# A change to a kernel

A Trainium2 kernel in Tile for eight cores. Each change is traced through the code before it is run; then its result is given, and at the end why.

## The inputs

From the reference program:

~~~python
kernel_name = 'mk_xattn_ffn_d1_seqx_r8_d7d099'
_drawn_inputs = setup_float32
def setup_float32(seed: int=0):
    np.random.seed(seed)
    _w = jnp.asarray
    def _rec_inputs():
        import jax
        import jax.numpy as jnp
        _rk = jax.random.key(0)
        x = 7.22e-05 + 1 * jax.random.normal(jax.random.fold_in(_rk, 1), (64, 64, 256), jnp.float32)
        _lenS = 64 - jax.random.randint(jax.random.fold_in(_rk, 7), (64,), 0, max(1, 64 // 4) + 1, jnp.int32)
        _lenS2 = 64 - jax.random.randint(jax.random.fold_in(_rk, 8), (64,), 0, max(1, 64 // 4) + 1, jnp.int32)
        _ctx_512P = jax.random.normal(jax.random.fold_in(_rk, 11), (64, 16, 64), jnp.float32)
        _ctx_512c = jax.random.dirichlet(jax.random.fold_in(_rk, 511), 0.3 * jnp.ones((16,), jnp.float32), (64, 64))
        _ctx_512t = jnp.einsum('bsk,bkd->bsd', _ctx_512c, _ctx_512P)
        _ctx_512t = _ctx_512t * jax.lax.rsqrt(jnp.mean(jnp.square(_ctx_512t)) + 1e-12) * 0.953939
        ctx_512 = -0.000514642 + 1.00011 * (_ctx_512t + 0.3 * jax.random.normal(jax.random.fold_in(_rk, 611), (64, 64, 64), jnp.float32))
        return (x, ctx_512)
    x, ctx_512 = _rec_inputs()
    def _L0_xattn_setup():
        import jax, jax.numpy as jnp
        import numpy as np
        B, S, E = (2, 256, 256)
        QH, KVH = (32, 8)
        D = E // QH
        G = QH // KVH
        DROPOUT = 1.0
        key = jax.random.key(0)
        k1, k2, k3 = jax.random.split(key, 3)
        q = jax.random.normal(k1, (B, S, E), dtype=jnp.float32)
        k = jax.random.normal(k2, (B, S, E // G), dtype=jnp.float32)
        v = jax.random.normal(k3, (B, S, E // G), dtype=jnp.float32)
        return {'q': q, 'k': k, 'v': v}
    _L0_xattn_all = _L0_xattn_setup()
    _L0_xattn_in = {k: v for k, v in _L0_xattn_all.items() if k in ()}
    del _L0_xattn_all
    def _L0_ffn_setup():
        import jax, jax.numpy as jnp
        import numpy as np
        HIDDEN = 256
        INTER = 96
        N_EXPERTS = 32
        TOP_K = 8
        key = jax.random.key(0)
        k = jax.random.split(key, 5)
        s = 1.0 / np.sqrt(HIDDEN)
        return {'hidden_states': jax.random.normal(k[0], (1, 128, HIDDEN), jnp.float32), 'gate_w': jax.random.normal(k[1], (HIDDEN, N_EXPERTS), jnp.float32) * s, 'w_gate': jax.random.normal(k[2], (N_EXPERTS, HIDDEN, INTER), jnp.float32) * s, 'w_up': jax.random.normal(k[3], (N_EXPERTS, HIDDEN, INTER), jnp.float32) * s, 'w_down': jax.random.normal(k[4], (N_EXPERTS, INTER, HIDDEN), jnp.float32) * (1.0 / np.sqrt(INTER))}
    _L0_ffn_all = _L0_ffn_setup()
    _L0_ffn_in = {k: v for k, v in _L0_ffn_all.items() if k in ('gate_w', 'w_gate', 'w_up', 'w_down')}
    del _L0_ffn_all
    return {'x': x, 'ctx_512': ctx_512, 'L0_ffn_gate_w': _L0_ffn_in['gate_w'], 'L0_ffn_w_gate': _L0_ffn_in['w_gate'], 'L0_ffn_w_up': _L0_ffn_in['w_up'], 'L0_ffn_w_down': _L0_ffn_in['w_down']}
def setup_float32(seed=0):
    import zlib
    import numpy as np
    out = dict(_drawn_inputs(seed))
    spreads = {}
    factors = {}
    for name, (base, spread) in spreads.items():
        noise = np.random.default_rng([zlib.crc32(name.encode()), seed]).standard_normal(out[name].shape)
        drawn = base * np.exp(spread * noise) if base else spread * noise
        out[name] = jnp.asarray(drawn.astype(out[name].dtype))
    for name, factor in factors.items():
        out[name] = (out[name] * factor).astype(out[name].dtype)
    return out
def setup_inputs():
    return {k: jnp.asarray(v).astype(jnp.bfloat16) for k, v in setup_float32(0).items()}
~~~

## The kernel

This version passes the check below. Lines that stand in the diff are not repeated here, as marked.

~~~python
import numpy as np
import ml_dtypes
import concourse.bass as bass
from concourse import mybir
F32 = mybir.dt.float32
BF16 = mybir.dt.bfloat16
# ... lines 7 to 12 stand in the diff
CAP = 2048
# ... lines 14 to 31 stand in the diff
    x, ctx = ins["x"], ins["ctx_512"]
    gw_d, wg_d, wu_d, wd_d = (ins["L0_ffn_gate_w"], ins["L0_ffn_w_gate"],
                              ins["L0_ffn_w_up"], ins["L0_ffn_w_down"])
# ... lines 35 to 106 stand in the diff
            nc.vector.bn_aggr(mv[:], s6[:])
            ve = st.tile([128, 1], F32, name="ve")
# ... lines 109 to 176 stand in the diff
                    for c in range(2):
# ... lines 178 to 300 stand in the diff
~~~

## The check

Each version is built for the chip and then run in the instruction-level simulator with its race detector on. The run must end, and the outputs must be finite and agree with the reference within bounds. A version can fail by a data race, a semaphore race, a deadlock, NaN or inf, wrong values, a read of memory that it has not written, or a refusal by the build. The simulator fills memory that was never written with NaN and refuses most reads of bytes that still belong to an earlier tile. Tile gives a tile its slot at its first write; tiles of one tag take their slots in the order in which the code first writes them, while other ready work may be reordered; a deadlock over slots is found when the kernel is built. The race detector takes semaphore waits and drains, with what follows from them, as order. Queue order serves between TensorE's matmuls and transposes, except in the row-tile case below; on another engine it does not order a compute instruction's write after an earlier compute instruction's read, whatever the distance. It also counts as data races, when nothing orders them, two engines on one PSUM bank and 32-partition quadrant, reads included; two matmuls from different row tiles of one tiling mode into one bank and quadrant; and two Pool instructions in which different Q7 cores both read or both write the same 16 partitions, the cores being counted from each operand's start partition. A wait on an engine's compute instruction covers its earlier compute instructions. Most reads of SBUF or PSUM bytes last written under another tensor's name are refused, padding included.

## Change 1, to the kernel above

~~~diff
--- before.py
+++ after.py
@@ -7,6 +7,7 @@
 ALU = mybir.AluOpType
 ACTF = mybir.ActivationFunctionType
 AX = mybir.AxisListType
+ENG = mybir.EngineType
 NC = 8
 NT = 4
 E = 32
@@ -14,18 +15,25 @@
 SCALE = 1.0 / float(np.sqrt(8.0))
 def input_shard_spec():
     ax = ("core_a", "core_b", "hbm")
-    return {"x": (ax, None, None), "ctx_512": (ax, None, None)}
+    return {
+        "L0_ffn_w_gate": (ax, None, None),
+        "L0_ffn_w_up": (ax, None, None),
+        "L0_ffn_w_down": (ax, None, None),
+    }
 def _consts():
     ident = np.eye(128, dtype=np.float32)
     upper = np.triu(np.ones((128, 128), np.float32), 1)
     ones = np.ones((128, 128), np.float32)
+    mall = np.zeros((128, 128), np.float32)
+    mall[::16, :] = 1.0
+    before = np.zeros((128, 8), np.float32)
+    for r in range(8):
+        before[16 * r, r + 1:] = 1.0
     selh = np.zeros((128, 16, 2, 64), np.float32)
     for p in range(128):
         h = p % 32
         selh[p, h // 2, h % 2, :] = 1.0
-    tbl = np.zeros((128, 16), np.float32)
-    tbl[:, :8] = 1.0
-    a = np.concatenate([ident, upper, ones, selh.reshape(128, 2048), tbl], 1)
+    a = np.concatenate([ident, selh.reshape(128, 2048), upper, ones, mall, before], 1)
     return a.astype(ml_dtypes.bfloat16)
 def kernel(tc, ins, outs):
     nc = tc.nc
@@ -35,72 +43,67 @@
     out = outs[0]
     cdram = nc.inline_tensor(_consts(), name="kconsts")
     groups = [list(range(8))]
-    pid = nc.vector.partition_id()
+    pid_sp = nc.sync.partition_id()
     with (
         tc.sbuf_pool(name="big", bufs=1) as big,
         tc.sbuf_pool(name="work", bufs=2) as work,
-        tc.sbuf_pool(name="st", bufs=2) as st,
+        tc.sbuf_pool(name="st", bufs=4) as st,
+        tc.psum_pool(name="ps", bufs=7) as ps,
+        tc.psum_pool(name="pacc", bufs=1) as pacc,
     ):
         xs = big.tile([128, NT, 256], BF16, name="xs")
-        xv = x[:, :, :].rearrange("(t two) s f -> (two s) t f", two=2)
-        for t in range(NT):
-            nc.sync.dma_start(out=xs[:, t, :], in_=xv[:, t, :])
         cs = big.tile([128, NT, 64], BF16, name="cs")
-        nc.scalar.dma_start(out=cs[:], in_=ctx[:, :, :].rearrange("(t two) s f -> (two s) t f", two=2))
-        con = big.tile([128, 128 * 3 + 2048 + 16], BF16, name="con")
-        nc.scalar.dma_start(out=con[:, 0:128], in_=cdram[:, 0:128])
-        cv = big.tile([128, 8, 64], BF16, name="cv")
-        cvv = ctx[:, :, :].rearrange("b s f -> s b f")
-        nc.scalar.dma_start(out=cv[0:64], in_=cvv)
-        nc.scalar.dma_start(out=cv[64:128], in_=cvv)
-        nc.scalar.dma_start(out=con[:, 128:], in_=cdram[:, 128:])
+        cv = big.tile([128, NT, 2, 64], BF16, name="cv")
+        NCON = 128 + 2048 + 384 + 8
+        con = big.tile([128, NCON], BF16, name="con")
         ident = con[:, 0:128]
-        upper = con[:, 128:256]
-        ones = con[:, 256:384]
-        selh = con[:, 384:384 + 2048].rearrange("p (h c) -> p h c", h=16)
-        tblc = con[:, 384 + 2048:]
+        selh = con[:, 128:128 + 2048].rearrange("p (h c) -> p h c", h=16)
+        upper = con[:, 2176:2304]
+        ones = con[:, 2304:2432]
+        mall = con[:, 2432:2560]
+        before = con[:, 2560:2568]
         gw = big.tile([128, 2, E], BF16, name="gw")
-        nc.sync.dma_start(out=gw[:], in_=gw_d[:, :].rearrange("(p j) e -> p j e", j=2))
-        wgr = big.tile([128, E, 2, 96], BF16, name="wgr")
-        wur = big.tile([128, E, 2, 96], BF16, name="wur")
-        wg = big.tile([128, 8, 2, 3, 128], BF16, name="wg")
-        wu = big.tile([128, 8, 2, 3, 128], BF16, name="wu")
-        wd = big.tile([128, 8, 3, 256], BF16, name="wd")
-        for q in range(8):
-            es = slice(4 * q, 4 * q + 4)
-            nc.sync.dma_start(out=wgr[:, es].rearrange("p e j i -> p e (j i)"),
-                              in_=wg_d[es, :, :].rearrange("e (p j) i -> p e (j i)", j=2))
-            nc.sync.dma_start(out=wur[:, es].rearrange("p e j i -> p e (j i)"),
-                              in_=wu_d[es, :, :].rearrange("e (p j) i -> p e (j i)", j=2))
-        for el in range(4):
-            for m in range(3):
-                nc.sync.dma_start(
-                    out=wd[32 * el:32 * el + 32, :, m, :],
-                    in_=wd_d[:, :, :].rearrange("(q el) (m i) h -> el m i q h", el=4, m=3)[el, m])
+        wgr = big.tile([128, 4, 2, 96], BF16, name="wgr")
+        wur = big.tile([128, 4, 2, 96], BF16, name="wur")
+        wds = big.tile([128, 3, 256], BF16, name="wds")
+        snd = [big.tile([128, 2, 2, 128], BF16, name=f"snd{m}") for m in range(3)]
+        wgu = [big.tile([128, NC, 2, 2, 128], BF16, name=f"wgu{m}") for m in range(3)]
+        wd = big.tile([128, NC, 3, 256], BF16, name="wd")
+        cz = big.tile([128, 4, NT, 8, 4, 8], BF16, name="cz")
+        vb = big.tile([128, 8, 8, 2, 9], BF16, name="vb")
         mhalf = big.tile([128, 1], F32, name="mhalf")
-        nc.gpsimd.memset(mhalf[:], -0.5)
-        cz = big.tile([128, NT, 4, 8, 4, 8], BF16, name="cz")
-        nc.vector.memset(cz[:], 0.0)
-        vb = big.tile([128, 8, 8, 2, 9], BF16, name="vb")
-        nc.gpsimd.memset(vb[:], 0.0)
-        nc.gpsimd.memset(vb[0:64, :, :, 0, 8:9], 1.0)
-        nc.gpsimd.memset(vb[64:128, :, :, 1, 8:9], 1.0)
-        for t in range(NT):
-            for g in range(4):
-                nc.gpsimd.tensor_copy(cz[:, t, g, :, g, :], cs[:, t, :].rearrange("p (k d) -> p k d", k=8))
-        nc.gpsimd.tensor_copy(vb[0:64, :, :, 0, 0:8], cv[0:64].rearrange("p b (k d) -> p b k d", k=8))
-        nc.gpsimd.tensor_copy(vb[64:128, :, :, 1, 0:8], cv[64:128].rearrange("p b (k d) -> p b k d", k=8))
-        for q in range(8):
-            for raw, w in ((wgr, wg), (wur, wu)):
-                for j in range(2):
-                    nc.gpsimd.tensor_copy(w[:, q, j].rearrange("p m (e i) -> p e m i", e=4),
-                                          raw[:, 4 * q:4 * q + 4, j, :].rearrange("p e (m i) -> p e m i", m=3))
+        mpid = big.tile([128, 128], BF16, name="mpid")
         x1 = big.tile([128, NT, 256], F32, name="x1")
         xT = big.tile([128, 2, 512], BF16, name="xT")
-        h = big.tile([128, 8, 3, 512], BF16, name="h")
-        wbc = big.tile([128, 8, 512], BF16, name="wbc")
-        lg = big.tile([128, NT, E], F32, name="lg")
-        def layernorm(src, dst):
+        h = big.tile([128, 3, NC, 512], BF16, name="h")
+        wbc = big.tile([128, NC, 512], BF16, name="wbc")
+        mk = big.tile([128, NT, E], BF16, name="mk")
+        wgt = big.tile([128, NT, E], F32, name="wgt")
+        fin = [big.tile([128, NC, 256], BF16, name=f"fin{t}") for t in range(NT)]
+        rcnt = [big.tile([128, E], BF16, name=f"rcnt{i}") for i in range(3)]
+        xv = x[:, :, :].rearrange("(t r two) s f -> r (two s) t f", t=NT, two=2)
+        cvw = ctx[:, :, :].rearrange("(t r two) s f -> r (two s) t f", t=NT, two=2)
+        cvv = ctx[:, :, :].rearrange("(t r two) s f -> r s t two f", t=NT, two=2)
+        nc.scalar.dma_start(out=con[:, 0:128], in_=cdram[:, 0:128])
+        nc.scalar.dma_start(out=wgr[:].rearrange("p e j i -> p e (j i)"),
+                            in_=wg_d[:, :, :].rearrange("e (p j) i -> p e (j i)", j=2))
+        nc.scalar.dma_start(out=wur[:].rearrange("p e j i -> p e (j i)"),
+                            in_=wu_d[:, :, :].rearrange("e (p j) i -> p e (j i)", j=2))
+        nc.sync.dma_start(out=xs[:, 0:1], in_=xv[bass.ds(pid_sp, 1), :, 0:1, :].rearrange("a p t f -> (a p) t f"))
+        nc.sync.dma_start(out=cs[:], in_=cvw[bass.ds(pid_sp, 1)].rearrange("a p t f -> (a p) t f"))
+        nc.sync.dma_start(out=xs[:, 1:4], in_=xv[bass.ds(pid_sp, 1), :, 1:4, :].rearrange("a p t f -> (a p) t f"))
+        nc.scalar.dma_start(out=con[:, 128:NCON], in_=cdram[:, 128:NCON])
+        for k in range(2):
+            for t in range(NT):
+                nc.sync.dma_start(out=cv[64 * k:64 * k + 64, t],
+                                  in_=cvv[bass.ds(pid_sp, 1), :, t].rearrange("a s two f -> (a s) two f"))
+        nc.sync.dma_start(out=gw[:], in_=gw_d[:, :].rearrange("(p j) e -> p j e", j=2))
+        for el in range(4):
+            nc.scalar.dma_start(out=wds[32 * el:32 * el + 32],
+                                in_=wd_d[:, :, :].rearrange("el (m i) h -> el i m h", m=3)[el])
+        def bank(dt=F32, cols=512):
+            return ps.tile([128, cols], dt, name="bk", tag="bk")
+        def ln_stats(src):
             s6 = st.tile([128, 6], F32, name="s6")
             nc.vector.bn_stats(s6[:], src)
             mv = st.tile([128, 2], F32, name="mv")
@@ -109,68 +112,96 @@
             nc.vector.tensor_scalar(out=ve[:], in0=mv[:, 1:2], scalar1=1e-5, scalar2=None, op0=ALU.add)
             rs = st.tile([128, 1], F32, name="rs")
             nc.gpsimd.tensor_tensor(out=rs[:], in0=ve[:], in1=mhalf[:], op=ALU.pow)
-            nc.vector.tensor_scalar(out=dst, in0=src, scalar1=mv[:, 0:1], scalar2=rs[:],
+            return mv, rs
+        def ln_apply(dst, src, s):
+            nc.vector.tensor_scalar(out=dst, in0=src, scalar1=s[0][:, 0:1], scalar2=s[1][:],
                                     op0=ALU.subtract, op1=ALU.mult)
         with (
-            tc.psum_pool(name="ap", bufs=4) as ap,
-            tc.psum_pool(name="gp", bufs=4) as gp,
+            tc.collective(replica_groups=groups, sems=11,
+                          shared_outs=[w[:] for w in wgu] + [wd[:]] + [f[:] for f in fin] + [r[:] for r in rcnt]) as cc,
+            tc.manual_schedule(engines={ENG.PE, ENG.DVE, ENG.Activation, ENG.Pool}),
         ):
-            def bank(dt=F32, cols=512):
-                return ap.tile([128, cols], dt, name="bk", tag="bk")
-            def attention(t):
-                xn = work.tile([128, 256], BF16, name="xn")
-                layernorm(xs[:, t, :], xn[:])
+            sem = list(cc.sems)
+            def send(dst, src, pat):
+                s = sem.pop(0)
+                inc = cc.remote_dma_broadcast_einops(dst, src, remote_sem=s, repeat=pat)
+                return lambda: cc.wait_inc(s, inc, acquire=[dst])
+            A = [dict() for _ in range(NT)]
+            def czcopy(t0, t1):
+                for g in range(4):
+                    nc.vector.tensor_copy(cz[:, g, t0:t1, :, g, :].rearrange("p t k d -> p (t k) d"),
+                                          cs[:, t0:t1, :].rearrange("p t (k d) -> p (t k) d", k=8))
+            def K(t):
                 kps = bank(BF16, 1024)
-                kv4 = kps[:].rearrange("p (c b g n) -> p c b g n", c=2, b=2, g=4)
+                kv = kps[:].rearrange("p (c b g n) -> p c b g n", c=2, b=2, g=4)
                 for c in range(2):
                     for g in range(4):
-                        nc.tensor.transpose(kv4[:, c, :, g, :],
-                                            cz[:, t, g, 4 * c:4 * c + 4].rearrange("p k g d -> p (k g d)"), ident)
-                KB = work.tile([128, 2, 2, 4, 64], BF16, name="KB")
+                        nc.tensor.transpose(kv[:, c, :, g, :],
+                                            cz[:, g, t, 4 * c:4 * c + 4].rearrange("p k g d -> p (k g d)"), ident)
+                KB = big.tile([128, 2, 2, 4, 64], BF16, name=f"KB{t}")
                 nc.scalar.copy(KB[:].rearrange("p c b g n -> p (c b g n)"), kps[:])
+                A[t]["KB"] = KB
+            def L(t):
+                xn = work.tile([128, 256], BF16, name="xn")
+                ln_apply(xn[:], xs[:, t, :], A[t]["s"])
                 qps = bank(BF16, 1024)
                 for c in range(2):
                     nc.tensor.transpose(qps[:, c * 128:c * 128 + 128], xn[:, c * 128:c * 128 + 128], ident)
-                qT = work.tile([128, 2, 128], BF16, name="qT")
+                qT = big.tile([128, 2, 128], BF16, name=f"qT{t}")
                 nc.scalar.copy(qT[:].rearrange("p c n -> p (c n)"), qps[:, 0:256])
+                A[t]["qT"] = qT
+            def Smm(t):
+                qT, KB = A[t]["qT"], A[t]["KB"]
                 sc = [bank() for _ in range(4)]
                 for c in range(2):
                     for b in range(2):
                         for r in range(4):
                             rr = slice(32 * r, 32 * r + 32)
-                            nc.tensor.matmul(sc[r][64 * b:64 * b + 64, 256 * c:256 * c + 256].rearrange("p (g n) -> p g n", g=4),
-                                             lhsT=qT[rr, c, 64 * b:64 * b + 64], rhs=KB[rr, c, b],
+                            nc.tensor.matmul(sc[r][64 * b:64 * b + 64, 256 * c:256 * c + 256],
+                                             lhsT=qT[rr, c, 64 * b:64 * b + 64],
+                                             rhs=KB[rr, c, b].rearrange("p g n -> p (g n)"),
                                              start=True, stop=True, tile_position=(32 * r, 64 * b))
-                nm = work.tile([128, 2, 4, 4], BF16, name="nm")
-                for r in range(4):
-                    nc.vector.tensor_reduce(out=nm[:, :, r, :], in_=sc[r][:].rearrange("p (c g n) -> p c g n", c=2, g=4),
+                A[t]["sc"] = sc
+                A[t]["nm"] = work.tile([128, 2, 4, 4], BF16, name="nm")
+            def Sred(t, rs):
+                for r in rs:
+                    nc.vector.tensor_reduce(out=A[t]["nm"][:, :, r, :],
+                                            in_=A[t]["sc"][r][:].rearrange("p (c g n) -> p c g n", c=2, g=4),
                                             axis=AX.X, op=ALU.max, negate=True)
+            def Sm(t):
                 nmr = work.tile([128, 4, 32], BF16, name="nmr")
-                nc.vector.tensor_copy(nmr[:], nm[:].rearrange("p c r g -> p (c r g)").unsqueeze(1).broadcast_to([128, 4, 32]))
+                nc.vector.tensor_copy(nmr[:], A[t]["nm"][:].rearrange("p c r g -> p (c r g)").unsqueeze(1).broadcast_to([128, 4, 32]))
                 mps = bank(BF16, 1024)
                 nc.tensor.transpose(mps[:, 0:128], nmr[:].rearrange("p r h -> p (r h)"), ident)
                 mT = work.tile([128, 128], BF16, name="mT")
                 nc.scalar.copy(mT[:], mps[:, 0:128])
-                st_ = [bank() for _ in range(4)]
+                A[t]["mT"] = mT
+            def T(t):
+                qT, KB, mT = A[t]["qT"], A[t]["KB"], A[t]["mT"]
+                sb = [bank() for _ in range(4)]
                 for b in range(2):
                     for c in range(2):
                         for j in range(2):
                             o = ((b * 2 + c) * 2 + j) * 64
                             for r in range(4):
                                 rr = slice(32 * r, 32 * r + 32)
-                                nc.tensor.matmul(st_[r][:, o:o + 64], lhsT=KB[rr, c, b, 2 * j:2 * j + 2, :].rearrange("p g n -> p (g n)"),
+                                nc.tensor.matmul(sb[r][:, o:o + 64],
+                                                 lhsT=KB[rr, c, b, 2 * j:2 * j + 2, :].rearrange("p g n -> p (g n)"),
                                                  rhs=qT[rr, c, 64 * b:64 * b + 64], start=True, stop=False,
                                                  tile_position=(32 * r, 0))
                             for r in range(4):
                                 rr = slice(32 * r, 32 * r + 32)
-                                nc.tensor.matmul(st_[r][:, o:o + 64], lhsT=selh[rr, 8 * c + 2 * r + j, :],
+                                nc.tensor.matmul(sb[r][:, o:o + 64], lhsT=selh[rr, 8 * c + 2 * r + j, :],
                                                  rhs=mT[rr, 64 * b:64 * b + 64], start=False, stop=True,
                                                  tile_position=(32 * r, 0))
-                P = []
+                A[t]["sb"] = sb
+            def X(t):
+                A[t]["P"] = []
                 for r in range(4):
                     pr = work.tile([128, 2, 2, 2, 64], BF16, name=f"P{r}")
-                    nc.scalar.activation(pr[:].rearrange("p b c j n -> p (b c j n)"), st_[r][:], ACTF.Exp, scale=SCALE)
-                    P.append(pr)
+                    nc.scalar.activation(pr[:].rearrange("p b c j n -> p (b c j n)"), A[t]["sb"][r][:], ACTF.Exp, scale=SCALE)
+                    A[t]["P"].append(pr)
+            def Vmm(t):
                 av = bank()
                 avv = av[:, 0:288].rearrange("p (h n) -> p h n", n=18)
                 for r in range(4):
@@ -178,123 +209,253 @@
                         for j in range(2):
                             for b in range(2):
                                 nc.tensor.matmul(avv[64 * b:64 * b + 64, 8 * c + 2 * r + j, :],
-                                                 lhsT=P[r][:, b, c, j, :],
+                                                 lhsT=A[t]["P"][r][:, b, c, j, :],
                                                  rhs=vb[:, 2 * t + b, 4 * c + r].rearrange("p g n -> p (g n)"),
                                                  start=True, stop=True, tile_position=(0, 64 * b))
-                avh = av[:, 0:288].rearrange("p (h n) -> p h n", n=9)
+                A[t]["av"] = av
+            def Vnorm(t):
+                avh = A[t]["av"][:, 0:288].rearrange("p (h n) -> p h n", n=9)
                 rc = st.tile([128, 32], F32, name="rc")
                 nc.vector.reciprocal(rc[:], avh[:, :, 8])
                 at = work.tile([128, 32, 8], F32, name="at")
                 nc.vector.tensor_tensor(out=at[:], in0=avh[:, :, 0:8], in1=rc[:].unsqueeze(2).broadcast_to([128, 32, 8]), op=ALU.mult)
                 nc.vector.tensor_tensor(out=x1[:, t, :], in0=at[:].rearrange("p h d -> p (h d)"), in1=xs[:, t, :], op=ALU.add)
+                A[t]["s2"] = ln_stats(x1[:, t, :])
+            def Vx(t):
                 xn2 = work.tile([128, 256], BF16, name="xn2")
-                layernorm(x1[:, t, :], xn2[:])
+                ln_apply(xn2[:], x1[:, t, :], A[t]["s2"])
                 tps = bank(BF16, 1024)
                 for j in range(2):
                     nc.tensor.transpose(tps[:, j * 128:j * 128 + 128], xn2[:].rearrange("p (a j) -> p j a", j=2)[:, j, :], ident)
                 nc.scalar.copy(xT[:, :, 128 * t:128 * t + 128], tps[:, 0:256].rearrange("p (j n) -> p j n", j=2))
+            def Lg(t):
                 lps = bank()
                 for j in range(2):
                     nc.tensor.matmul(lps[:, 0:E], lhsT=xT[:, j, 128 * t:128 * t + 128], rhs=gw[:, j, :],
                                      start=(j == 0), stop=(j == 1))
-                nc.vector.tensor_copy(lg[:, t, :], lps[:, 0:E])
-            def ffn1(half, steps):
-                ts_ = slice(256 * half, 256 * half + 256)
-                for s in steps:
-                    g = gp.tile([128, 512], F32, name="gu", tag="gu")
-                    u = gp.tile([128, 512], F32, name="gu", tag="gu")
-                    for w, ps in ((wg, g), (wu, u)):
-                        for k in range(2):
-                            q, m = divmod(2 * s + k, 3)
-                            for j in range(2):
-                                nc.tensor.matmul(ps[:, 256 * k:256 * k + 256],
-                                                 lhsT=w[:, q, j, m],
-                                                 rhs=xT[:, j, ts_], start=(j == 0), stop=(j == 1))
-                    sg = work.tile([128, 512], BF16, name="sg")
-                    nc.scalar.activation(sg[:], g[:], ACTF.Silu)
-                    hv = h[:].rearrange("p q m n -> p (q m) n")[:, 2 * s:2 * s + 2, ts_]
-                    nc.vector.tensor_tensor(out=hv, in0=sg[:].rearrange("p (k n) -> p k n", k=2),
-                                            in1=u[:].rearrange("p (k n) -> p k n", k=2), op=ALU.mult)
-            for t in range(4):
-                attention(t)
-            mk = big.tile([128, NT, E], BF16, name="mk")
-            wgt = big.tile([128, NT, E], F32, name="wgt")
-            for t in range(NT):
+                l = lps[:, 0:E]
                 t8 = st.tile([128, 8], F32, name="t8")
-                nc.vector.max(out=t8[:], in_=lg[:, t, :])
+                nc.vector.max(out=t8[:], in_=l)
+                d = st.tile([128, E], F32, name="d")
+                nc.vector.tensor_scalar(out=d[:], in0=l, scalar1=t8[:, 0:1], scalar2=None, op0=ALU.subtract)
                 z = st.tile([128, E], F32, name="z")
-                nc.vector.match_replace(out=z[:], in_to_replace=t8[:], in_values=lg[:, t, :], imm_value=-3.0e38)
-                nc.vector.tensor_tensor(out=mk[:, t, :], in0=z[:], in1=lg[:, t, :], op=ALU.not_equal)
-                nmx = st.tile([128, 1], F32, name="nmx")
-                nc.vector.tensor_scalar(out=nmx[:], in0=t8[:, 0:1], scalar1=-1.0, scalar2=None, op0=ALU.mult)
-                ex = st.tile([128, E], F32, name="ex")
-                nc.scalar.activation(ex[:], lg[:, t, :], ACTF.Exp, bias=nmx[:])
+                nc.vector.match_replace(out=z[:], in_to_replace=t8[:], in_values=l, imm_value=-3.0e38)
+                nc.vector.tensor_tensor(out=mk[:, t, :], in0=z[:], in1=l, op=ALU.not_equal)
+                th = st.tile([128, E], F32, name="th")
+                nc.scalar.activation(th[:], d[:], ACTF.Tanh, scale=0.5)
+                A[t]["th"] = th
+            def Wt(t):
+                th = A[t]["th"]
+                om = st.tile([128, E], F32, name="om")
+                nc.vector.tensor_scalar(out=om[:], in0=th[:], scalar1=-1.0, scalar2=1.0, op0=ALU.mult, op1=ALU.add)
+                nc.vector.reciprocal(om[:], om[:])
                 pm = st.tile([128, E], F32, name="pm")
+                nc.vector.scalar_tensor_tensor(out=pm[:], in0=th[:], scalar=1.0, in1=om[:], op0=ALU.add, op1=ALU.mult)
+                pk = st.tile([128, E], F32, name="pk")
                 den = st.tile([128, 1], F32, name="den")
-                nc.vector.scalar_tensor_tensor(out=pm[:], in0=ex[:], scalar=1.0, in1=mk[:, t, :], op0=ALU.mult, op1=ALU.mult, accum_out=den[:])
+                nc.vector.scalar_tensor_tensor(out=pk[:], in0=pm[:], scalar=1.0, in1=mk[:, t, :], op0=ALU.mult, op1=ALU.mult, accum_out=den[:])
                 rd = st.tile([128, 1], F32, name="rd")
                 nc.vector.reciprocal(rd[:], den[:])
-                nc.vector.tensor_scalar(out=wgt[:, t, :], in0=pm[:], scalar1=rd[:], scalar2=None, op0=ALU.mult)
-            cps = bank()
-            for t in range(NT):
-                nc.tensor.matmul(cps[:, 0:E], lhsT=ones, rhs=mk[:, t, :], start=(t == 0), stop=(t == NT - 1))
-            cnt = big.tile([128, E], F32, name="cnt")
-            nc.vector.tensor_copy(cnt[:], cps[:, 0:E])
-            allc = big.tile([128, NC, E], F32, name="allc")
-            with tc.collective(replica_groups=groups, shared_outs=[allc[:]], sems=1) as cc:
-                inc = cc.remote_dma_broadcast_einops(allc[:], cnt[:], remote_sem=cc.sems[0], repeat="R p f -> S p R f")
-                cc.wait_inc(cc.sems[0], inc, acquire=[allc[:]])
-            for s in range(12):
-                ffn1(0, [s])
-            for s in range(12):
-                ffn1(1, [s])
-            am = st.tile([128, NC, E], F32, name="am")
-            nc.vector.tensor_tensor(out=am[:], in0=allc[:], in1=tblc[:, bass.ds(8 - pid, 8)].unsqueeze(2).broadcast_to([128, NC, E]), op=ALU.mult)
-            off = st.tile([128, E], F32, name="off")
-            nc.vector.tensor_reduce(out=off[:], in_=am[:].rearrange("p r e -> p e r"), axis=AX.X, op=ALU.add)
-            pps = bank()
-            ppv = pps[:, 0:128].rearrange("p (t e) -> p t e", t=NT)
-            for t in range(NT):
-                for t2 in range(t):
-                    nc.tensor.matmul(ppv[:, t, :], lhsT=ones, rhs=mk[:, t2, :], start=(t2 == 0), stop=False)
-                nc.tensor.matmul(ppv[:, t, :], lhsT=upper, rhs=mk[:, t, :], start=(t == 0), stop=True)
-            pos = st.tile([128, NT, E], F32, name="pos")
-            nc.vector.tensor_tensor(out=pos[:], in0=ppv, in1=off[:].unsqueeze(1).broadcast_to([128, NT, E]), op=ALU.add)
-            wf = big.tile([128, NT, E], BF16, name="wf")
-            nc.vector.scalar_tensor_tensor(out=wf[:].rearrange("p t e -> p (t e)"), in0=pos[:].rearrange("p t e -> p (t e)"), scalar=float(CAP),
-                                           in1=wgt[:].rearrange("p t e -> p (t e)"), op0=ALU.is_lt, op1=ALU.mult)
-            wrep = big.tile([128, NT, E, 32], BF16, name="wrep")
-            nc.gpsimd.tensor_copy(wrep[:].rearrange("p t e i -> p (t e) i"),
-                                  wf[:].rearrange("p t e -> p (t e)").unsqueeze(2).broadcast_to([128, NT * E, 32]))
-            for q in range(8):
-                wps = bank()
-                for t in range(NT):
-                    nc.tensor.matmul(wps[:, 128 * t:128 * t + 128], lhsT=wrep[:, t, 4 * q:4 * q + 4, :].rearrange("p e i -> p (e i)"),
-                                     rhs=ident, start=True, stop=True)
-                nc.scalar.copy(wbc[:, q, :], wps[:])
-        hw = big.tile([128, 8, 3, 512], BF16, name="hw")
-        for half in range(2):
-            hs = slice(256 * half, 256 * half + 256)
-            for q in range(8):
-                nc.vector.tensor_tensor(out=hw[:, q, :, hs], in0=h[:, q, :, hs],
-                                        in1=wbc[:, q, hs].unsqueeze(1).broadcast_to([128, 3, 256]), op=ALU.mult)
-        fin = big.tile([128, NT, NC, 256], BF16, name="fin")
-        with (
-            tc.psum_pool(name="dp", bufs=1) as dp,
-            tc.collective(replica_groups=groups, shared_outs=[fin[:]], sems=NT) as cc,
-        ):
-            for t in range(NT):
-                acc = dp.tile([128, 256], F32, name=f"acc{t}")
+                wo = wgt[:, t, :]
+                if t < 2:
+                    wf = st.tile([128, E], BF16, name="wf")
+                    A[t]["wf"] = wf
+                    wo = wf[:]
+                nc.vector.tensor_scalar(out=wo, in0=pk[:], scalar1=rd[:], scalar2=None, op0=ALU.mult)
+            waits = {}
+            def Cnt(i):
+                cps = bank()
+                tl = [0, 1] if i == 0 else [i + 1]
+                for k, t in enumerate(tl):
+                    nc.tensor.matmul(cps[:, 0:E], lhsT=ones, rhs=mk[:, t, :], start=(k == 0), stop=(k == len(tl) - 1))
+                cn = st.tile([128, E], BF16, name="cn")
+                nc.scalar.copy(cn[:], cps[:, 0:E])
+                waits[i] = send(rcnt[i][:], cn[0:16, :], "R p f -> S (R p) f")
+            def Pos(t):
+                waits[t - 1]()
+                pp = bank()
+                po = pp[:, 0:E]
+                nc.tensor.matmul(po, lhsT=upper, rhs=mk[:, t, :], start=True, stop=False)
+                nc.tensor.matmul(po, lhsT=mall, rhs=rcnt[0][:], start=False, stop=False)
+                if t == 3:
+                    nc.tensor.matmul(po, lhsT=mall, rhs=rcnt[1][:], start=False, stop=False)
+                nc.tensor.matmul(po, lhsT=mpid[:], rhs=rcnt[t - 1][:], start=False, stop=True)
+                wf = st.tile([128, E], BF16, name="wf")
+                nc.vector.scalar_tensor_tensor(out=wf[:], in0=po, scalar=float(CAP), in1=wgt[:, t, :], op0=ALU.is_lt, op1=ALU.mult)
+                A[t]["wf"] = wf
+            def Wr(t):
+                wrep = work.tile([128, E, 32], BF16, name="wrep")
+                nc.gpsimd.tensor_copy(wrep[:], A[t]["wf"][:].unsqueeze(2).broadcast_to([128, E, 32]))
+                A[t]["wrep"] = wrep
+            def Wb(t):
+                for k in range(2):
+                    wp = bank()
+                    for q in range(4):
+                        qq = 4 * k + q
+                        nc.tensor.matmul(wp[:, 128 * q:128 * q + 128],
+                                         lhsT=A[t]["wrep"][:, 4 * qq:4 * qq + 4, :].rearrange("p e i -> p (e i)"),
+                                         rhs=ident, start=True, stop=True)
+                    nc.scalar.copy(wbc[:, 4 * k:4 * k + 4, 128 * t:128 * t + 128], wp[:].rearrange("p (q n) -> p q n", q=4))
+            def F(t, s):
+                ts_ = slice(128 * t, 128 * t + 128)
+                m, q0 = s // 2, 4 * (s % 2)
+                gb, ub = bank(), bank()
+                for k, b_ in ((0, gb), (1, ub)):
+                    for q in range(4):
+                        for j in range(2):
+                            nc.tensor.matmul(b_[:, 128 * q:128 * q + 128], lhsT=wgu[m][:, q0 + q, k, j, :],
+                                             rhs=xT[:, j, ts_], start=(j == 0), stop=(j == 1))
+                sg = work.tile([128, 512], BF16, name="sg", tag="sg", bufs=3)
+                nc.scalar.activation(sg[:], gb[:], ACTF.Silu)
+                nc.vector.tensor_tensor(out=h[:, m, q0:q0 + 4, ts_], in0=sg[:].rearrange("p (q n) -> p q n", q=4),
+                                        in1=ub[:].rearrange("p (q n) -> p q n", q=4), op=ALU.mult)
+            def W(t, m):
+                ts_ = slice(128 * t, 128 * t + 128)
+                nc.vector.tensor_tensor(out=h[:, m, :, ts_], in0=h[:, m, :, ts_], in1=wbc[:, :, ts_], op=ALU.mult)
+            def Dmm(t):
+                ts_ = slice(128 * t, 128 * t + 128)
+                acc = pacc.tile([128, 256], F32, name="acc")
                 n = 0
-                for q in range(8):
-                    for m in range(3):
-                        nc.tensor.matmul(acc[:], lhsT=hw[:, q, m, 128 * t:128 * t + 128], rhs=wd[:, q, m, :],
-                                         start=(n == 0), stop=(n == 23))
+                for m in range(3):
+                    for q in range(8):
+                        nc.tensor.matmul(acc[:], lhsT=h[:, m, q, ts_], rhs=wd[:, q, m, :], start=(n == 0), stop=(n == 23))
                         n += 1
+                A[t]["acc"] = acc
+            ov = out[:, :, :].rearrange("(t r two) s f -> t (two s) r f", t=NT, two=2)
+            def Do(t):
                 ot = big.tile([128, 256], BF16, name=f"ot{t}")
-                nc.vector.tensor_tensor(out=ot[:], in0=acc[:], in1=x1[:, t, :], op=ALU.add)
-                inc = cc.remote_dma_broadcast_einops(fin[:, t], ot[:], remote_sem=cc.sems[t], repeat="R p f -> S p R f")
-                cc.wait_inc(cc.sems[t], inc, acquire=[fin[:, t]])
-        ov = out[:, :, :].rearrange("(r t two) s f -> t (two s) r f", r=NC, t=NT)
-        for t in range(NT):
-            nc.sync.dma_start(out=ov[t], in_=fin[:, t])
+                nc.vector.tensor_tensor(out=ot[:], in0=A[t]["acc"][:], in1=x1[:, t, :], op=ALU.add)
+                send(fin[t][:], ot[:], "R p f -> S p R f")()
+                nc.sync.dma_start(out=ov[t], in_=fin[t][:])
+            nc.gpsimd.memset(mhalf[:], -0.5)
+            nc.vector.memset(cz[:], 0.0)
+            A[0]["s"] = ln_stats(xs[:, 0, :])
+            czcopy(0, 1)
+            K(0)
+            L(0)
+            wl = []
+            for m in range(3):
+                for k, raw in ((0, wgr), (1, wur)):
+                    nc.gpsimd.tensor_copy(snd[m][:, k].rearrange("p j (e i) -> p j e i", e=4),
+                                          raw[:, :, :, 32 * m:32 * m + 32].rearrange("p e j i -> p j e i"))
+                wl.append(send(wgu[m][:], snd[m][:], "R p k j c -> S p R k j c"))
+                if m == 0:
+                    for t in range(1, NT):
+                        A[t]["s"] = ln_stats(xs[:, t, :])
+            nc.gpsimd.memset(vb[:], 0.0)
+            nc.gpsimd.memset(vb[0:64, :, :, 0, 8:9], 1.0)
+            nc.gpsimd.memset(vb[64:128, :, :, 1, 8:9], 1.0)
+            for k in range(2):
+                pp_ = slice(64 * k, 64 * k + 64)
+                nc.gpsimd.tensor_copy(vb[pp_, :, :, k, 0:8], cv[pp_].rearrange("p t b (k d) -> p (t b) k d", k=8))
+            wl.append(send(wd[:], wds[:], "R p m h -> S p R m h"))
+            pidp = nc.gpsimd.partition_id()
+            nc.gpsimd.tensor_copy(mpid[:], before[:, bass.ds(pidp, 1)].broadcast_to([128, 128]))
+            Smm(0)
+            czcopy(1, 4)
+            K(1)
+            L(1)
+            Sred(0, range(4))
+            Sm(0)
+            T(0)
+            Smm(1)
+            X(0)
+            Sred(1, range(4))
+            Sm(1)
+            K(2)
+            K(3)
+            L(2)
+            Vmm(0)
+            Vnorm(0)
+            T(1)
+            L(3)
+            X(1)
+            Vx(0)
+            for w in wl:
+                w()
+            Smm(2)
+            F(0, 0)
+            Lg(0)
+            Sred(2, range(0, 2))
+            Vmm(1)
+            F(0, 1)
+            Vnorm(1)
+            Wt(0)
+            Wr(0)
+            F(0, 2)
+            Sred(2, range(2, 4))
+            Vx(1)
+            F(0, 3)
+            Sm(2)
+            Wb(0)
+            F(0, 4)
+            T(2)
+            Lg(1)
+            F(0, 5)
+            X(2)
+            Smm(3)
+            Wt(1)
+            Wr(1)
+            Sred(3, range(0, 2))
+            F(1, 0)
+            W(0, 0)
+            Cnt(0)
+            Sred(3, range(2, 4))
+            Sm(3)
+            W(0, 1)
+            T(3)
+            F(1, 1)
+            X(3)
+            W(0, 2)
+            Vmm(2)
+            F(1, 2)
+            Vnorm(2)
+            Dmm(0)
+            F(1, 3)
+            Vx(2)
+            Do(0)
+            Wb(1)
+            F(1, 4)
+            Lg(2)
+            Vmm(3)
+            F(1, 5)
+            Wt(2)
+            Cnt(1)
+            F(2, 0)
+            W(1, 0)
+            F(2, 1)
+            W(1, 1)
+            Vnorm(3)
+            W(1, 2)
+            F(2, 2)
+            Dmm(1)
+            Vx(3)
+            F(2, 3)
+            Pos(2)
+            Wr(2)
+            Lg(3)
+            Do(1)
+            F(2, 4)
+            Cnt(2)
+            Wt(3)
+            Wb(2)
+            F(2, 5)
+            F(3, 0)
+            W(2, 0)
+            F(3, 1)
+            W(2, 1)
+            Pos(3)
+            Wr(3)
+            F(3, 2)
+            W(2, 2)
+            Dmm(2)
+            F(3, 3)
+            Wb(3)
+            Do(2)
+            F(3, 4)
+            W(3, 0)
+            F(3, 5)
+            W(3, 1)
+            W(3, 2)
+            Dmm(3)
+            Do(3)
~~~

### Trace

1. The diff, in order.
- Imports gain `ENG`. The shard spec moves from `x`/`ctx_512` to the three expert weights (4 experts a core).
- `_consts` is reordered and gains `mall` and `before`: 128+2048+384+8 = 2568 columns.
- Pools: `st` bufs 4, `ps` bufs 7, `pacc` bufs 1.
- `big` gains `snd`, `wgu` and `rcnt` (3 tiles of [128, 32] BF16), and `fin` becomes 4 tiles.
- Loads use `pid_sp`; batches become `(t r two)`.
- Attention is cut into `K, L, Smm, Sred, Sm, T, X, Vmm, Vnorm, Vx`.
- The router becomes `Lg, Wt, Cnt, Pos, Wr, Wb`; the FFN `F, W, Dmm, Do`.
- One collective with `sems=11`, and a hand-written order under `manual_schedule`.

2. Constants and slices. `ident` 0:128, `selh` 128:2176, `upper` 2176:2304, `ones` 2304:2432, `mall` 2432:2560, `before` 2560:2568. The concatenation has the same order, and `NCON` = 2568. This agrees.

3. Token layout. With `(t r two)`, batch b = 16t + 2r + two. Core r reads `xv[bass.ds(pid_sp, 1)]`, giving partition 64·two + s. The output view `t (two s) r f` takes rank r's rows from `fin[t][:, r]`. The last tile, t=3, r=7, two=1, is b = 63. Input and output agree.

4. Weights. `snd[m]` places expert e, inner i at column 32e+i for both `wgr` and `wur`. `wds[32*el:...]` holds the same row order for `w_down`. The broadcast `S p R k j c` puts core R's experts 4R..4R+3 at `wgu[m][:, R]`, and `wrep[:, 4*qq:4*qq+4]` gives the matching router weights for group qq. Contraction uses j of `(p j)`, and `xT` is cut with `(a j)`. The indices match.

5. PSUM slots: do 7 banks suffice, with `pacc` holding the eighth? All `bk` tiles are 2 KiB. `T(0)` leaves 4 `sb` banks unread when `Smm(1)` asks for 4 more, which makes 8 before `X(0)` in text. At the eighth, PE waits for the release of `sb[0]`. That release needs `X(0)` on ScalarE, whose preceding work (`mT` of `Sm(0)`, copies of `L(1)`) needs no later PE instruction. So ScalarE proceeds and frees the bank; no cycle appears across engines. A middle stretch: `Smm(2)` 4, `F(0,0)` 2, `Lg(0)` 1, which is 7. `T(2)` 4, `Lg(1)` 1, `F(0,5)` 2, again 7. `T(3)` plus `F(1,1)` is 6. `acc` is consumed in `Do(t)` before `Dmm(t+1)` each time.

6. Row tiles and banks. In `Smm` the bank `sc[r]` receives only row tile r, and in `T` `sb[r]` likewise. Each `o` block gets its start and its stop before the next block in that bank starts. The Trainium skill's PSUM page says that a second `first_mm` clears the bank's bits in the quadrants written, which harms only an open group; none is open here. `Lg` gives each VectorE instruction only one PSUM tensor input, `l`, with `t8` and `z` in SBUF, so the two-PSUM-input rule is kept.

7. Rotating SBUF tags. `P{r}` has two slots: `X(2)` follows `Vmm(0)`, and `X(3)` follows `Vmm(1)`. `wrep`: `Wr(2)` follows `Wb(0)`, `Wr(3)` follows `Wb(1)`. `mv` has four slots: the fifth statistic, in `Vnorm(0)`, follows `L(0)`. No cycle. The growth in `big` is well below the limit: `wgu` 24 KiB, `h` 24 KiB, `fin` 16 KiB, `wd` 12 KiB, the rest smaller.

8. Router arithmetic. tanh(d/2) gives (1+th)/(1-th) = e^d, with `om` between 1 and 2; no zero divide. For t < 2 at most 2048 tokens exist in tiles 0 and 1, so the exclusive position is at most 2047, below `CAP`; skipping the cap is sound. For t=2 the position is local `upper`, all of `rcnt[0]`, and `rcnt[1]` of lower ranks through `mpid`. For t=3 `rcnt[1]` is added in full and `rcnt[2]` in part. Row 16r of `before` is 1 in columns above r, as needed. Counts reach 256 for two tiles, exact in BF16.

9. Semaphores: `sem.pop(0)` is called for 3 `wgu`, 1 `wd`, 3 `rcnt` and 4 `fin`, which is 11 and equals `sems=11`. Each semaphore has one `send` call, so no two `send` calls share a count.

10. Is each broadcast waited on before its destination is read? `wl` holds the three `wgu` waits and the `wd` wait; `for w in wl: w()` runs before `F(0, 0)` and `Dmm(0)`. `Do` calls its wait at once: `send(fin[t][:], ot[:], ...)()`. For counts, `waits[i] = send(rcnt[i][:], cn[0:16, :], ...)` only stores a closure. The only call is in `Pos`: `waits[t - 1]()`.
- `Pos(2)` calls `waits[1]`, acquiring `rcnt[1]`.
- `Pos(3)` calls `waits[2]`, acquiring `rcnt[2]`.
- `waits[0]` is stored by `Cnt(0)` and never called anywhere in the schedule.

11. Yet `Pos(2)` runs `nc.tensor.matmul(po, lhsT=mall, rhs=rcnt[0][:], ...)`, and `Pos(3)` repeats it. Those 128 partitions are written by eight cores' remote transfers under the fifth semaphore, for which no `wait_inc` exists.

12. Can the wait for `rcnt[1]` cover it? Every core issues its `Cnt(0)` transfer before `Cnt(1)`. The Trainium skill's DMA page says that two DMAs through the same engine are not ordered in their writes, and that the ordering available is the completion semaphore. Its note on strongly ordered increments concerns one SDMA engine, and gives nothing across the 16. `Cnt(1)`'s source `cn` depends on `mk[:, 2]`, not on `rcnt[0]`, so no sender waits for its first transfer either. Waiting on peers' `wd` came earlier and says nothing about later counts. The long interval between `Cnt(0)` and `Pos(2)` makes the bytes likely to be present, but it is not an order.

13. Remaining places. `mhalf`, `cz`, `vb` and `mpid` are each written before first use in the schedule. In `W` the in-place multiply of `h` stays on VectorE, and `Dmm` follows it. No other read lacks its writer.

14. Ranking. Steps 10 to 12 give a pair that nothing orders on any schedule: remote writes of `rcnt[0]` and the TensorE reads in `Pos(2)`. Since the transfer is early in time, finite values probably arrive, so an unwritten read is less likely than a race report. A builder check on the unacquired destination is a smaller possibility, as is a complaint about the semaphore never waited on. The forecast is a data race on `rcnt[0]`.

Verdict before the run: it fails with a data race (chance of passing: 9 in 100).

### Result

The version failed with a data race.

~~~text
concourse.bass_interp.WorkerRaceCondition: Worker process crashed during simulation: 1 (exit code 1), 2 (exit code 1), 3 (exit code 1), 4 (exit code 1), 5 (exit code 1), 6 (exit code 1), 7 (exit code 1), 8 (exit code 1)
Worker 1 raised bass_rust.RaceCondition: Multi-core race on rcnt0_140: prior op issued by core 0, current op issued by core 0 (detected on core 0)
READ(rcnt0_140) without proper synchronization with prior op WRITE(rcnt0_140) that updates collective_4_88 to 2, but this READ only waited on collective_4_88 >= 0.
Prior Instruction I-969 :  PL RemoteDMABroadcastHostgenTriggerAnt wait:S[Activation_88]>=37 out=[dt.bfloat16@rcnt0_140_set:[[32, 128], [1, 32]]] in=[dt.bfloat16@cn_967_set:[[32, 16], [1, 32]]] contiguous_bytes=64 remote_sem=105 remote_sem_name=collective_4_88 local_sem_update=SyncUpdate(sync_type='semaphore', id=125, ant_name='DMAHOSTGEN1_88', update_mode='sem-add-imm', update_value=16, update_reg=None) src_stride_d=0 src_stride_i=262144 src_stride_j=0 dst_stride_s=4194304 dst_stride_i=262144 dst_stride_j=0 dim_i=16 dim_j=1 dst_shared=False cce=0 cce_dtype=0 replica_group_size=8 port_peer_only [cut]
Current Instruction I-1450 :  PE Matmult wait:S[DMAHOSTGEN1_88]>=32 out=[dt.float32@bk_1448_set:[[512, 128], [1, 32]]] in=[dt.bfloat16@rcnt0_140_set:[[32, 128], [1, 32]], dt.bfloat16@con_114_set+2432:[[2568, 128], [1, 128]]] start_tensor_calc=False stop_tensor_calc=False tile_size=(128, 128) tile_position=(0, 0) ldweights=False  update:S[PE_88]++1 layer=timed_kernel
Prior Instruction Traceback:
File "kernel.py", line 402, in kernel
Cnt(0)
File "kernel.py", line 273, in Cnt
waits[i] = send(rcnt[i][:], cn[0:16, :], "R p f -> S (R p) f")
File "kernel.py", line 127, in send
inc = cc.remote_dma_broadcast_einops(dst, src, remote_sem=s, repeat=pat)
~~~

## Trying a fix

Steps 10 to 12 found this fault. I-969 is the send of `Cnt(0)` on `collective_4_88`; I-1450 is a matmul of `Pos(2)` reading `rcnt0_140` with `mall` (column 2432). It waits for count 0 because `waits[0]` is never called. `Pos(2)` must declare that count first.

~~~diff
--- before.py
+++ after.py
@@ -273,4 +273,6 @@
                 waits[i] = send(rcnt[i][:], cn[0:16, :], "R p f -> S (R p) f")
             def Pos(t):
+                if t == 2:
+                    waits[0]()
                 waits[t - 1]()
                 pp = bank()
~~~

`Pos(2)` now acquires `rcnt[0]` before its matmuls, and `Pos(3)` comes later, so both reads follow all 16 counts. The other ten semaphores already have their waits. No slot, tile or semaphore is added, and each peer's `Cnt(0)` needs nothing from `Pos(2)`, so no cycle is expected. What remains is a fault that the race hid in the cap, the last tiles or the values; the traced arithmetic agrees with the layout, which makes that less likely. Chance of passing: 88 in 100.

The patched version passed the check.

The pass confirms that `rcnt[0]` lacked only its own wait and that the race hid no second fault the check sees; the patched version was not run on a chip. The patch cures the fault and gives up no part of the change. The cause's "`Pos(2)` must declare that count first" is too narrow: a call in `Cnt(0)`, right after its `send`, also precedes both reads. No other stored wait is left uncalled.

## Why change 1 failed

The rule comes from the tools' settled facts: `cc.wait_inc` holds this core's later accesses to the buffers it acquires, and a matmul here that reads `rcnt[0]` is no such access, so waiting for `rcnt[1]` does not guard `rcnt[0]`. Before the change the counts went out in one broadcast, and `cc.wait_inc(cc.sems[0], inc, acquire=[allc[:]])` stood on the next line.

No line or message shows stale bytes, but that the `rcnt[0]` transfer is issued before the `rcnt[1]` one on every core does not rule them out on a chip; a chip is not run.

The trace in hindsight. Step 10 decided it: "`waits[0]` is stored by `Cnt(0)` and never called anywhere in the schedule". Step 11 named the read and the semaphore. The recount agrees: 3 + 1 + 3 + 4 = 11 semaphores, columns 2432 to 2560 for `mall`, 2048 tokens in the first two tiles. The result settles the doubt of step 14 between a race, an unwritten read and a builder complaint: the build accepted the kernel and the detector reported the race. The run does not test step 12's argument that the wait for `rcnt[1]` does not cover `rcnt[0]`: `waits[1]()` executes nothing by itself, and in `Pos(2)` the first read of `rcnt[1]`, the matmul with `mpid`, stands after the reported matmul with `mall`. Step 7 is wrong to call its sizes growth in `big`: `h`, `fin` and `wd` took 24, 16 and 12 KiB before the change too, `wgu` replaces `wg` and `wu` of 12 KiB each, and with `hw` gone and `wgr` and `wur` cut from 12 to 1.5 KiB each, `big` shrinks. The patched version's pass bears out the placement in `Pos(2)`, since `Pos(3)` got no call of its own for `rcnt[0]`.

To carry over. Where a broadcast's wait is stored as a closure for a later call, list every stored wait and every buffer read, and check that each received buffer's own wait is called before its first read; a wait for a later transfer into another buffer does not count for it.
